# Two-layer transformer block with masked cross-attention, self-attention and expert feed-forward

A Trainium2 kernel in raw Bass, and a series of changes to it. Each change is traced through the code, then its result is given.

The kernel gives the tensor, scalar, vector, Pool and sync engines one instruction stream each and orders them with explicit semaphores. Matmul results go to named PSUM banks: `claim` takes the next bank of a ring and waits until the bank's previous tile is released, `filled` waits for the producer, and `taken` waits for the consumer's release. SBUF space is shared through `Room`, which hands out consecutive words of a larger tensor such as slots 10 to 15 of `PT`. Layer 0 adds its mask to the scores by matmuls into the score banks, and the score matmuls then accumulate on it. In self-attention, row maxima from the vector engine are split into two bf16 parts by Pool's `parts`, then transposed by the tensor engine and copied by the scalar engine.

## The inputs

The reference program's inputs, by name, type and shape:

~~~text
x: float32 [2, 512, 128]
ctx_768: float32 [2, 154, 96]
mask_1x1xSxS2_bk0: bool [1, 1, 512, 154]
L0_xattn_ln_gamma: float32 [128]
L0_xattn_ln_beta: float32 [128]
L0_xattn_Wq: float32 [128, 1024]
L0_xattn_Wkv: float32 [96, 2048]
L0_xattn_Wo: float32 [1024, 128]
L0_xattn_bo: float32 [128]
L0_ffn_gate_w: float32 [8, 128]
L0_ffn_up_w: float32 [8, 128, 128]
L0_ffn_up_b: float32 [8, 128]
L0_ffn_down_w: float32 [8, 128, 128]
L0_ffn_down_b: float32 [8, 128]
L0_ffn_sh_up_w: float32 [128, 128]
L0_ffn_sh_up_b: float32 [128]
L0_ffn_sh_down_w: float32 [128, 128]
L0_ffn_sh_down_b: float32 [128]
L1_xattn_Wq: float32 [128, 512]
L1_xattn_Wk: float32 [96, 512]
L1_xattn_Wv: float32 [96, 512]
L1_xattn_Wo: float32 [512, 128]
L1_xattn_bo: float32 [128]
L1_ffn_Wq: float32 [128, 128]
L1_ffn_Wk: float32 [128, 128]
L1_ffn_Wv: float32 [128, 128]
L1_ffn_Wo: float32 [128, 128]
L1_ffn_g1: float32 [128]
L1_ffn_b1: float32 [128]
L1_ffn_g2: float32 [128]
L1_ffn_b2: float32 [128]
L1_ffn_Wg: float32 [128, 8]
L1_ffn_W1: float32 [8, 128, 64]
L1_ffn_W2: float32 [8, 64, 128]
~~~

## The kernel

This version passes the check below. Parts that the changes do not touch are left out, as marked.

~~~python
import struct
from contextlib import ExitStack
import concourse.bass as bass
from concourse import mybir
F32 = mybir.dt.float32
BF16 = mybir.dt.bfloat16
U32 = mybir.dt.uint32
ALU = mybir.AluOpType
ACT = mybir.ActivationFunctionType
AX = mybir.AxisListType
P = 128
EPS = 1e-5
MINUS_ONES = struct.unpack("<f", bytes([0x80, 0xBF] * 2))[0]
BLOCKED = -float(2.0 ** 100)
def build(nc, t, out):
    B, S, D = t["x"].shape
    _, T, C = t["ctx_768"].shape
    QT = S // P
    R = T - P
    STRIP = 32
    G4 = 4
    DH = 64
    H0 = t["L0_xattn_Wq"].shape[1] // DH
    H1 = t["L1_xattn_Wq"].shape[1] // DH
    E = t["L0_ffn_up_w"].shape[0]
    HS, DS = 16, 8
    XSCALE = float(DH) ** -0.5
    SSCALE = float(DS) ** -0.5
    EH = t["L1_ffn_W1"].shape[2]
    CHUNKS = [(c, min(P, G4 * T - c), list(range(c // T, (min(c + P, G4 * T) - 1) // T + 1)))
              for c in range(0, G4 * T, P)]
    BLOCKS = [(k, h) for k, (_, _, hs) in enumerate(CHUNKS) for h in hs]
    FIRST = [BLOCKS.index((k, hs[0])) for k, (_, _, hs) in enumerate(CHUNKS)]
    assert (B, S, D, DH, QT) == (2, 512, 128, 64, 4) and R <= STRIP and HS * DS == D and 2 * EH == P
    ctx = ExitStack()
    with ctx:
        def sb(name, shape, dt=F32):
            return ctx.enter_context(nc.sbuf_tensor(name, shape, dt))
        def sem(name):
            return ctx.enter_context(nc.semaphore(name))
        class Room:
            def __init__(self, tensor):
                self.tensor, self.used = tensor, 0
            def take(self, n, dt=F32):
                v = self.tensor[:, self.used:self.used + n]
                self.used += n
                return v if dt is F32 else v.bitcast(dt)
        NPT = 16
        PT = sb("PT", [P, NPT, S])
        m = Room(PT[:, 10:NPT, :].rearrange("p c s -> p (c s)"))
        x = sb("x", [P, B, QT, D])
        OT_ = sb("OT", [P, (H0 // 2 + 1) * S])
        xh = sb("xh", [P, B, QT, D])
        xT = sb("xT", [P, B, S])
        ident = sb("ident", [P, P])
        identb = sb("identb", [P, P], BF16)
        swapb = sb("swapb", [P, P], BF16)
        rows = sb("rows", [16, P])
        cols = sb("cols", [P, 16])
        bo = sb("bo", [P, 3, D])
        mhalf = sb("mhalf", [P, 16])
        stats = sb("stats", [P, B, QT, 6])
        mv = sb("mv", [P, B, QT, 2])
        ve = sb("ve", [P, B, QT])
        rstd = sb("rstd", [P, B, QT])
        v2 = sb("v2", [P, B, QT])
        r2 = sb("r2", [P, B, QT])
        ctxm = m.take(B * C).rearrange("p (b c) -> p b c", b=B)
        ctxr = m.take(B * C).rearrange("p (b c) -> p b c", b=B)[0:STRIP]
        ctxT = m.take(B * G4 * T).rearrange("p (b r k) -> p b r k", b=B, r=G4)
        masku = m.take(QT * T // 2, mybir.dt.uint8).rearrange("p (w q k) -> p w q k", w=2, q=QT)
        maskb = m.take(QT * T, BF16).rearrange("p (w q k) -> p w q k", w=2, q=QT)
        Wqk = m.take(2 * D).rearrange("p (i d) -> p i d", i=2)
        maskf = OT_[:, 0:QT * T].rearrange("p (q k) -> p q k", q=QT)
        allow = sb("allow", [P, QT, 4])
        own = sb("own", [P, len(BLOCKS)])
        class Layer:
            pass
        xa = []
        for n, H in enumerate((H0, H1)):
            a = Layer()
            a.n, a.H, a.G = n, H, H // G4
# ... lines 83 to 101 left out
        OT = OT_[:, :].rearrange("p (c s) -> p c s", s=S)
        spare = sb("spare", [P, 2 * QT * G4 * DH])
        PQ_SLOTS = 6
# ... lines 105 to 148 left out
        TERMS = 6 * DS
        wide_v = QT * HS * STRIP
        m.used = xa[0].words - B * wide_v
        VS = [m.take(wide_v) for _ in range(B)]
        VS = [v.rearrange("p (q h d) -> p q h d", q=QT, h=HS) for v in VS]
        m = Room(spare)
        OS = m.take(2 * S).rearrange("p (i s) -> p i s", i=2)
        On = m.take(QT * HS * DS).rearrange("p (q h d) -> p q h d", q=QT, h=HS)
        zs = sb("zs", [P, 2, QT, G4])
        scratch = nc.dram_tensor("parts_scratch", [B, 2, 6, P, S], BF16).ap()
        pS = [ctx.enter_context(nc.psum_tensor(f"pS{i}", [P, 1024], F32)) for i in range(2)]
        pT = [ctx.enter_context(nc.psum_tensor(f"pT{i}", [P, 512], F32)) for i in range(2)]
        pC = [ctx.enter_context(nc.psum_tensor(f"pC{i}", [P, 512], F32)) for i in range(2)]
        BANK = {f"{r}{i}": b[i] for r, b in (("S", pS), ("T", pT), ("C", pC)) for i in range(2)}
        FULL = {n: sem(f"{n}_full") for n in BANK}
        FREE = {n: sem(f"{n}_free") for n in BANK}
        RING = {"S": ("S0", "S1"), "T": ("T0", "T1"), "C": ("C0", "C1"), "W": ("T0", "T1", "C1"), "A": ("C0",)}
        uses = {r: 0 for r in RING}
        turns = {n: 0 for n in BANK}
        at = {}
        W = {k: sem(f"ld_{k}") for k in ("x0", "x1", "ctx", "rows", "mask", "Wq0", "Wk0", "Wv0", "Wo0", "bo", "gate",
                                         "upw", "dnw", "Wq1", "Wk1", "Wv1", "Wo1", "Wg", "Ws", "W1", "W2")}
        ident_ready = sem("ident_ready")
        swap_ready = sem("swap_ready")
        consts = sem("consts")
        ctx_ready = sem("ctx_ready")
        ctx_pads = sem("ctx_pads")
        wv_pads = sem("wv_pads")
        p_ready = sem("p_ready")
        nm_ready = sem("nm_ready")
# ... lines 179 to 202 left out
        AHEAD = units[1].index((1, H1 // G4 - 1))
        PARKS = (3, 4)
        STACK_LOADS = 4
        def filled(eng, key):
            bank, turn = at[key]
            eng.wait_ge(FULL[bank], turn + 1)
            return BANK[bank]
        def freed(key):
            return FREE[at[key][0]]
        def taken(eng, key):
            eng.wait_ge(freed(key), at[key][1] + 1)
# ... lines 214 to 218 left out
        def _(pe):
            mm = nc.tensor.matmul
            tr = nc.tensor.transpose
            def claim(ring, key):
                bank = RING[ring][uses[ring] % len(RING[ring])]
                assert key not in at, key
                at[key] = (bank, turns[bank])
                if turns[bank]:
                    pe.wait_ge(FREE[bank], turns[bank])
                uses[ring] += 1
                turns[bank] += 1
                return BANK[bank]
            def warm(ring, count):
                bank = RING[ring][uses[ring] % len(RING[ring])]
                if turns[bank]:
                    pe.wait_ge(FREE[bank], turns[bank])
                for _ in range(count):
                    mm(BANK[bank][:, 0:S].rearrange("p (q k) -> p q k", q=QT), identb[:, :],
                       identb[:, :].unsqueeze(1).broadcast_to([P, QT, P]), start=True, stop=True)
            def full(key):
                return FULL[at[key][0]]
            def xt(stage, b, ring="C"):
                pe.wait_ge(xh_ready, stage * B + b + 1)
                ps = claim(ring, ("xT", stage, b))
                for q in range(QT):
                    last = tr(ps[:, q * P:(q + 1) * P], xh[:, b, q, :], ident[:, :])
                last.then_inc(full(("xT", stage, b)), 1)
# ... lines 246 to 260 left out
            def keysT(a):
# ... lines 262 to 265 left out
                for c in range(a.H // 2):
                    ps = claim("C", ("kT", n, c))
                    mm(ps[:, 0:B * T].rearrange("p (b k) -> p b k", b=B), a.Wk[:, c * P:(c + 1) * P],
                       ctxT[:, :, 0, :], start=True, stop=True).then_inc(full(("kT", n, c)), 1)
            def queries(a, u):
                n, uu = a.n, units[a.n]
# ... lines 272 to 278 left out
                for c in range(2):
                    ps = claim("T", ("q", n, u, c))
                    mm(ps[:, :], a.Wq[:, (2 * g + c) * P:(2 * g + c + 1) * P], xT[:, b, :],
                       start=True, stop=True).then_inc(full(("q", n, u, c)), 1)
            def context_values(a, b, ks):
                n = a.n
# ... lines 285 to 289 left out
                for k in ks:
# ... lines 291 to 293 left out
                    mm(o, ctxT[:, b, :, :].rearrange("c r k -> c (r k)")[:, c0:c0 + size],
                       wv[:, :, hs[0]:hs[-1] + 1, :], start=True, stop=True).then_inc(full(("v", n, b, k)), 1)
            def scores(a, u, q):
                n, uu = a.n, units[a.n]
                if u == len(uu):
                    return
                b, g = uu[u]
                if q == 0:
                    if n == 0 and u == 0:
                        pe.wait_ge(mask_ready, 1)
                        pe.wait_ge(swap_ready, 1)
                    for i in range(2):
                        taken(pe, ("kT", n, 2 * g + i))
                        taken(pe, ("q", n, u, i))
                ps = claim("S", ("s", n, u, q))
                if n == 0:
                    for w, one in enumerate((identb, swapb)):
                        for e in range(2):
                            r = slice(DH * e, DH * (e + 1))
                            mm(ps[:, 512 * e:512 * e + 2 * T].rearrange("p (j k) -> p j k", j=2),
                               one[r, :], maskb[r, w, q, :].unsqueeze(1).broadcast_to([DH, 2, T]),
                               start=(w == 0), stop=False, skip_group_check=True)
                for i in range(2):
                    for e in range(2):
                        r = slice(DH * e, DH * (e + 1))
                        last = mm(ps[:, 512 * e + T * i:512 * e + T * (i + 1)], a.QT[r, u % 2, i, q * P:(q + 1) * P],
                                  a.KT[r, 2 * g + i, b, :], start=(n == 1), stop=True, skip_group_check=True)
                last.then_inc(full(("s", n, u, q)), 1)
            def cross(a, ahead=None):
# ... lines 323 to 392 left out
            def gate(n, b, ring="C"):
                taken(pe, ("xT", 1 + 3 * n, b))
                if n == 0:
                    taken(pe, "gateT")
                else:
                    pe.wait_ge(W["Wg"], 16)
                ps = claim(ring, ("gate", n, b))
                for q in range(QT):
                    last = mm(ps[:, q * E:(q + 1) * E], xT[:, b, q * P:(q + 1) * P],
                              gateT[:, :] if n == 0 else Wg[:, :], start=True, stop=True)
                last.then_inc(full(("gate", n, b)), 1)
            def up(n, b, e):
                if e == 0:
                    pe.wait_ge(W["upw"] if n == 0 else W["W1"], 32 if n == 0 else 16)
                if n == 0:
                    ps = claim("T", ("up", n, b, e))
                    last = mm(ps[:, :], upw[:, e, :], xT[:, b, :], start=True, stop=True)
                else:
                    ps = claim("S", ("up", n, b, e))
                    for i in range(2):
                        w = W1[:, 4 * e + 2 * i:4 * e + 2 * i + 2, :].rearrange("p e h -> p (e h)")
                        last = mm(ps[:, S * i:S * (i + 1)], w, xT[:, b, :], start=True, stop=True)
                last.then_inc(full(("up", n, b, e)), 1)
            def weight_rows(n, b, ring="C"):
                pe.wait_ge(cparts_ready, B * n + b + 1)
                ps = claim(ring, ("cT", n, b))
                for q in range(QT):
                    last = tr(ps[0:3 * E, q * 64:(q + 1) * 64].bitcast(BF16),
                              cparts[:, b, q, :, :].rearrange("p a e -> p (a e)"), identb[:, :])
                last.then_inc(full(("cT", n, b)), 1)
                if n == 0:
                    ps = claim("C", ("combT", b))
                    for q in range(QT):
                        last = tr(ps[0:E, q * P:(q + 1) * P], comb[:, b, q, :], ident[:, :])
                    last.then_inc(full(("combT", b)), 1)
            def weights(n, b, e):
                taken(pe, ("cT", n, b))
                if (n, b, e) == (0, 0, 0):
                    pe.wait_ge(consts, 2)
                if n == 0:
                    ps = claim("T", ("cb", n, b, e))
                    last = mm(ps[:, :], selc[:, e, :], cT[:, b, :], start=True, stop=True)
                else:
                    ps = claim("S", ("cb", n, b, e))
                    for i in range(4):
                        last = mm(ps[EH * (i % 2):EH * (i % 2 + 1), S * (i // 2):S * (i // 2 + 1)],
                                  selc[:, 4 * e + i, 0:EH], cT[:, b, :], start=True, stop=True)
                last.then_inc(full(("cb", n, b, e)), 1)
            def downs(n, b, e, qs=range(QT)):
                first, last_e = (-2, E - 1) if n == 0 else (0, E // 2 - 1)
                if e == first and qs[0] == 0:
                    claim("S", ("dn", n, b))
                    pe.wait_ge(W["dnw"] if n == 0 else W["W2"], 48 if n == 0 else 16)
                ps = BANK[at[("dn", n, b)][0]]
                if e == -2:
                    taken(pe, ("combT", b))
                elif e == -1:
                    taken(pe, ("up", n, b, E))
                elif n == 0:
                    taken(pe, ("cb", n, b, e))
                else:
                    taken(pe, ("cb", n, b, e // 2))
                for q in qs:
                    t_ = slice(q * P, (q + 1) * P)
                    if e == -2:
                        h, w = combT[:, b, t_], dnb[:, :]
                    else:
                        k = e % (E + 1) if n == 0 else e
                        h, w = hidden(n, b)[:, k, t_], dnw[:, k, :] if n == 0 else W2[:, k, :]
                    last = mm(ps[:, q * D:(q + 1) * D], h, w, start=(e == first and q == 0),
                              stop=(e == last_e), skip_group_check=True)
                if e == last_e and qs[-1] == QT - 1:
                    last.then_inc(full(("dn", n, b)), 1)
            def ffn0():
# ... lines 467 to 477 left out
                for b in range(B):
                    downs(0, b, -2)
                    downs(0, b, -1)
                    for e in range(E):
# ... lines 482 to 488 left out
                        if b == 1 and e == 4:
                            xt(2, 0)
                        if b == 1 and e == 5:
                            queries(xa[1], 0)
                        if b == 1 and e == 7:
                            scores(xa[1], 0, 0)
            def ffn1_first(u, kt):
                u -= len(units[2]) - 3
                if (u, kt) == (0, 0):
                    xt(4, 0, "W")
                if (u, kt) == (0, 1):
                    gate(1, 0, "S")
                if (u, kt) == (0, 2):
                    up(1, 0, 0)
                if (u, kt) == (0, 3):
                    up(1, 0, 1)
                if (u, kt) == (1, 1):
                    weight_rows(1, 0, "W")
                if u == 1 and kt >= 2:
                    weights(1, 0, kt - 2)
                if u == 2:
                    downs(1, 0, kt, (0, 1))
            def ffn1_last():
                xt(4, 1)
                warm("C", 4)
                gate(1, 1)
                for e in range(2):
                    up(1, 1, e)
                warm("C", 8)
                weight_rows(1, 1)
                warm("C", 3)
                for e in range(2):
                    weights(1, 1, e)
                warm("C", 5)
                for e in range(E // 2):
                    downs(1, 1, e)
            def self_in(b):
                pe.wait_ge(W["Ws"], 64)
                pe.wait_ge(wqk_ready, 2)
                xt(3, b)
                taken(pe, ("xT", 3, b))
                for i in range(2):
                    ps = claim("C", ("qk", b, i))
                    mm(ps[:, :], Wqk[:, i, :], xT[:, b, :],
                       start=True, stop=True).then_inc(full(("qk", b, i)), 1)
                ps = claim("C", ("vs", b))
                for q in range(QT):
                    last = mm(ps[:, q * D:(q + 1) * D], xT[:, b, q * P:(q + 1) * P], Ws[:, 2, :],
                              start=True, stop=True)
                last.then_inc(full(("vs", b)), 1)
            def self_attention():
                uu, G = units[2], HS // G4
                pairs = iter([(u, k) for u in range(len(uu)) for k in range(8)])
                def score_pair():
                    u, k = next(pairs, (None, None))
                    if u is None:
                        return
                    b, g = uu[u]
                    if g == 0 and k == 0:
                        pe.wait_ge(stacked, 16 * STACK_LOADS * (b + 1))
                    q = k // 2
                    ps = claim("S", ("ss", u, k))
                    for i in range(2):
                        c, r = 2 * g + k % 2, slice(64 * i, 64 * i + TERMS)
                        last = mm(ps[:, 512 * i:512 * i + 512], stackq[b][r, c, q * P:(q + 1) * P],
                                  stackk[b][r, c, :], start=True, stop=True)
                    last.then_inc(full(("ss", u, k)), 1)
                def values(u, kt, pv):
                    b, g = uu[u]
                    taken(pe, ("sst", u, kt, G4 - 1))
                    for j in range(G4):
                        last = mm(pv[STRIP * j:STRIP * (j + 1), :], VS[b][:, kt, G4 * g + j, :],
                                  PT[:, (4 * kt + j) % NPT, :], start=(kt == 0), stop=(kt == QT - 1))
                    last.then_inc(full(("spv", u)) if kt == QT - 1 else p_used, 1)
                def maxima(u):
                    pe.wait_ge(mp_ready, u + 1)
                    ps = claim("W", ("smT", u))
                    for q in range(QT):
                        last = tr(ps[0:8, q * 64:(q + 1) * 64].bitcast(BF16),
                                  mparts[:, u % 2, q, :, :].rearrange("p a h -> p (a h)"), identb[:, :])
                    last.then_inc(full(("smT", u)), 1)
                def back(u):
                    taken(pe, ("spv", u))
                    ps = claim("A", ("sO", u))
                    for q in range(QT):
                        last = tr(ps[:, q * P:(q + 1) * P], OS[:, u % 2, q * P:(q + 1) * P], ident[:, :])
                    last.then_inc(full(("sO", u)), 1)
                def row_outT(b):
                    taken(pe, ("sO", b * G + G - 1))
                    ps = claim("W", ("onT", b))
                    for q in range(QT):
                        last = tr(ps[:, q * P:(q + 1) * P], On[:, q, :, :].rearrange("p h d -> p (h d)"), ident[:, :])
                    last.then_inc(full(("onT", b)), 1)
                def row_project(b):
                    taken(pe, ("onT", b))
                    ps = claim("S", ("sproj", b))
                    for q in range(QT):
                        last = mm(ps[:, q * D:(q + 1) * D], OT[:, b, q * P:(q + 1) * P], Ws[:, 3, :],
                                  start=True, stop=True)
                    last.then_inc(full(("sproj", b)), 1)
                warm("W", 20)
                for k in range(10):
                    score_pair()
                    if k:
                        warm("W", 3)
                maxima(0)
                warm("W", 6)
                self_in(1)
                for _ in range(2):
                    score_pair()
                warm("W", 6)
                for u in range(len(uu)):
                    b, g = uu[u]
                    if g == 0:
                        taken(pe, ("vs", b))
                    pe.wait_ge(mrow_ready, 16 * 4 * (u + 1))
                    for kt in range(QT):
                        for j in range(G4):
                            c, r = (G4 * g + j) // 2, slice(64 * (j % 2), 64 * (j % 2) + TERMS + 2)
                            ps = claim("W", ("sst", u, kt, j))
                            mm(ps[:, :], stackk[b][r, c, kt * P:(kt + 1) * P], stackq[b][r, c, :],
                               start=True, stop=True).then_inc(full(("sst", u, kt, j)), 1)
                            if j == 1:
                                score_pair()
# ... lines 613 to 647 left out
        def _(act):
            A = nc.scalar
            cp = A.copy
            def xt(stage, b):
                ps = filled(act, ("xT", stage, b))
                if stage in (0, 3, 4):
                    c = {0: 0, 3: 2, 4: 4}[stage]
                    if (stage, b) == (0, 0):
                        taken(act, "cols")
                    A.activation(xT[:, b, :], ps[:, :], ACT.Identity, bias=cols[:, c + 1:c + 2],
                                 scale=cols[:, c:c + 1]).then_inc(freed(("xT", stage, b)), 1)
                else:
                    cp(xT[:, b, :], ps[:, :]).then_inc(freed(("xT", stage, b)), 1)
# ... lines 661 to 685 left out
            def self_in(b):
                xt(3, b)
                for k in range(2):
                    for i in range(2):
                        if k == 0:
                            src = filled(act, ("qk", b, i))[:, :]
                            if b:
                                act.wait_ge(parked[i], 16 * PARKS[i])
                        else:
                            taken(act, ("qk", b, i))
                            src = qkr[:, i, :]
                        cp(qk[i][k], src).then_inc(rounded[i], 1)
                ps = filled(act, ("vs", b))
                act.wait_ge(vpads_ready, b + 1)
                cp(VS[b][:, :, :, 0:DS], ps[:, :].rearrange("p (q h d) -> p q h d", q=QT, h=HS))\
                    .then_inc(freed(("vs", b)), 1)
# ... lines 702 to 750 left out
            def gate(n, b):
                act.wait_ge(lg_ready, B * n + b + 1)
                A.activation(ex[:, b, :, :], ex[:, b, :, :], ACT.Exp).then_inc(ex_ready, 1)
            def up(n, b, e):
                ps = filled(act, ("up", n, b, e))
                if n == 0:
                    A.activation(hidden(n, b)[:, e, :], ps[:, :], ACT.Silu, bias=cols[:, 6 + e:7 + e]).then_inc(freed(("up", n, b, e)), 1)
                else:
                    A.activation(hidden(n, b)[:, 2 * e:2 * e + 2, :].rearrange("p e s -> p (e s)"), ps[:, :],
                                 ACT.Relu).then_inc(freed(("up", n, b, e)), 1)
            def weight_rows(n, b):
                ps = filled(act, ("cT", n, b))
                cp(cT[:, b, :], ps[0:3 * E, 0:256].bitcast(BF16)).then_inc(freed(("cT", n, b)), 1)
                if n == 0:
                    ps = filled(act, ("combT", b))
                    cp(combT[:, b, :], ps[0:E, :]).then_inc(freed(("combT", b)), 1)
# ... lines 767 to 788 left out
            def ffn1_last():
                xt(4, 1)
                gate(1, 1)
                for e in range(2):
                    up(1, 1, e)
                weight_rows(1, 1)
            def self_attention():
                uu, G = units[2], HS // G4
                def maxima(u):
                    ps = filled(act, ("smT", u))
                    if u >= 2:
                        act.wait_ge(mrow_ready, 16 * 4 * (u - 1))
                    cp(mT[:, u % 2, :], ps[0:8, 0:256].bitcast(BF16)).then_inc(freed(("smT", u)), 1)
                def back(u):
                    ps = filled(act, ("spv", u))
                    cp(OS[:, u % 2, :], ps[:, :]).then_inc(freed(("spv", u)), 1)
                def row_outT(b):
                    ps = filled(act, ("onT", b))
                    cp(OT[:, b, :], ps[:, :]).then_inc(freed(("onT", b)), 1)
                maxima(0)
                self_in(1)
# ... lines 810 to 831 left out
            act.dma_start(ctxr[0:R, :, :], t["ctx_768"][:, P:T, :].rearrange("b k c -> k b c")).then_inc(W["ctx"], 16)
            act.dma_start(xa[0].Wk[0:C, :], t["L0_xattn_Wkv"][:, 0:H0 * DH]).then_inc(W["Wk0"], 16)
            act.dma_start(xa[0].Wv[0:C, :], t["L0_xattn_Wkv"][:, H0 * DH:2 * H0 * DH]).then_inc(W["Wv0"], 16)
            ps = filled(act, "ctxT")
            rows_ = ps[0:C, 0:B * T].rearrange("c (b k) -> c b k", b=B)
            cp(ctxT[0:C, :, 0, :], rows_).then_inc(ctx_ready, 1)
            cp(ctxT[0:C, :, 1:G4, :], rows_.unsqueeze(2).broadcast_to([C, B, G4 - 1, T])).then_inc(freed("ctxT"), 1)
            keysT(xa[0])
            ps = filled(act, "cols")
# ... lines 841 to 849 left out
        def _(dve):
            V = nc.vector
            tt = V.tensor_tensor
            def seq(ins):
                link(dve, "dve", ins)
            def statistics(stage, b):
                src = y if stage == 4 else x
                if stage == 0:
                    dve.wait_ge(W[f"x{b}"], 16)
                for q in range(QT):
                    ins = V.bn_stats(stats[:, b, q, :], src[:, b, q, :])
                seq(ins)
                for q in range(QT):
                    ins = V.bn_aggr(mv[:, b, q, :], stats[:, b, q, :])
                ins.then_inc(stats_ready, 1)
# ... lines 865 to 877 left out
            def keysT(a, cs):
                for c in cs:
                    ps = filled(dve, ("kT", a.n, c))
                    V.tensor_scalar(a.KT[:, c, :, :].rearrange("p b k -> p (b k)"), ps[:, 0:B * T], XSCALE, None,
                                    ALU.mult).then_inc(freed(("kT", a.n, c)), 1)
            def queries(a, u):
                if u >= len(units[a.n]):
# ... lines 885 to 887 left out
            def context_values(a, b, ks):
                for k in ks:
                    c0, size, hs = CHUNKS[k]
                    ps = filled(dve, ("v", a.n, b, k))
                    v = ps[0:size, 0:a.G * len(hs) * DH].rearrange("p (g j d) -> p g j d", g=a.G, d=DH)
                    for j in range(len(hs)):
                        ins = V.tensor_scalar(a.VB[0:size, b, :, FIRST[k] + j, 0:DH], v[:, :, j, :],
                                              own[0:size, FIRST[k] + j:FIRST[k] + j + 1], None, ALU.mult)
                    ins.then_inc(freed(("v", a.n, b, k)), 1)
            def self_in(b):
                for k in range(2):
                    for i in range(2):
                        dve.wait_ge(rounded[i], 2 * b + k + 1)
                        if k == 0:
                            src = filled(dve, ("qk", b, i))[:, :]
                            tt(qkr[:, i, :], src, qk[i][0], ALU.subtract).then_inc(freed(("qk", b, i)), 1)
                        else:
                            if b:
                                dve.wait_ge(parked[i], 16 * PARKS[i])
                            tt(qk[i][2], qkr[:, i, :], qk[i][1], ALU.subtract).then_inc(thirds[i], 1)
            def maxima(a, u, q0, q1):
                n, uu = a.n, units[a.n]
                if u == len(uu):
                    return
                for q in range(q0, q1):
                    ps = filled(dve, ("s", n, u, q))
                    V.tensor_reduce(nm[:, u % 2, q, :],
                                    ps[:, :].rearrange("p (e k) -> p e k", e=2)[:, :, 0:2 * T].rearrange(
                                        "p e (i k) -> p i e k", i=2), AX.X, ALU.max, negate=True)\
                        .then_inc(nm_ready, 1)
            def cross(a, ahead=None):
# ... lines 919 to 923 left out
                def divide(u, q):
# ... lines 925 to 929 left out
                    o = pq(n, u, q).rearrange("p (j k) -> p j k", j=G4)
                    tt(o, o, r.unsqueeze(2).broadcast_to([P, G4, T]), ALU.mult).then_inc(p_ready, 1)
                def project(b):
                    dve.wait_ge(xb_ready, B * 2 * n + b + 1)
                    ps = filled(dve, ("proj", n, b))
                    row = x[:, b, :, :].rearrange("p q d -> p (q d)")
                    tt(row, ps[:, :], row, ALU.add).then_inc(freed(("proj", n, b)), 1)
                    taken(dve, ("proj", n, b))
                    statistics(2 * n + 1, b)
# ... lines 939 to 982 left out
            def logits(n, b):
# ... lines 984 to 987 left out
                seq(V.tensor_reduce(g1[:, b, :, 0], l, AX.X, ALU.max))
                tt(ex[:, b, :, :], l, g1[:, b, :, 0:1].broadcast_to([P, QT, E]), ALU.subtract).then_inc(lg_ready, 1)
            def gate(n, b):
                e_, z = ex[:, b, :, :], g1[:, b, :, 1:2]
# ... lines 992 to 1023 left out
                seq(V.tensor_copy(p2, r))
                tt(p3, r, p2, ALU.subtract).then_inc(cparts_ready, 1)
            def weights(n, b, e):
                ps = filled(dve, ("cb", n, b, e))
                if e == 0:
                    ups = E + 1 if n == 0 else 2
                    taken(dve, ("up", n, b, ups - 1))
                    taken(dve, ("up", n, b, ups - 2))
                h = hidden(n, b)[:, e, :] if n == 0 else \
                    hidden(n, b)[:, 2 * e:2 * e + 2, :].rearrange("p e s -> p (e s)")
                tt(h, h, ps[:, :], ALU.mult).then_inc(freed(("cb", n, b, e)), 1)
            def downs(n, b):
                dve.wait_ge(xb_ready, B * (1 + 2 * n) + b + 1)
                ps = filled(dve, ("dn", n, b))
                row = x[:, b, :, :].rearrange("p q d -> p (q d)")
                tt(row, row, ps[:, 0:S], ALU.add).then_inc(freed(("dn", n, b)), 1)
            def ffn0():
                logits(0, 0)
# ... lines 1042 to 1069 left out
            def ffn1_last():
                logits(1, 1)
                gate(1, 1)
                for e in range(2):
                    weights(1, 1, e)
                downs(1, 1)
            def self_attention():
                uu, G = units[2], HS // G4
                pairs = iter([(u, k) for u in range(len(uu)) for k in range(8)])
                def maxima(count):
                    for _ in range(count):
                        u, k = next(pairs, (None, None))
                        if u is None:
                            return
                        ps = filled(dve, ("ss", u, k))
                        j = 2 * (k % 2)
                        V.tensor_reduce(mx[:, u % 2, k // 2, j:j + 2], ps[:, :].rearrange("p (i k) -> p i k", i=2),
                                        AX.X, ALU.max).then_inc(freed(("ss", u, k)), 1)
                def back(u):
                    b, g = uu[u]
                    ps = filled(dve, ("sO", u))
                    v = ps[:, :].rearrange("p (q j d) -> p q j d", q=QT, j=G4)
                    z = zs[:, u % 2, :, :]
                    seq(V.reciprocal(z, v[:, :, :, DS]))
                    tt(On[:, :, G4 * g:G4 * (g + 1), :], v[:, :, :, 0:DS],
                       z.unsqueeze(3).broadcast_to([P, QT, G4, DS]), ALU.mult).then_inc(freed(("sO", u)), 1)
                def row_project(b):
                    ps = filled(dve, ("sproj", b))
                    row = y[:, b, :, :].rearrange("p q d -> p (q d)")
                    tt(row, ps[:, 0:S], row, ALU.add).then_inc(freed(("sproj", b)), 1)
                    taken(dve, ("sproj", b))
                    statistics(4, b)
                maxima(8)
                normalise(3, 1)
                maxima(2)
                self_in(1)
                maxima(2)
                for u in range(len(uu)):
                    b, g = uu[u]
                    for kt in range(QT):
                        maxima(1)
                        if kt == 0 and u:
                            back(u - 1)
                        maxima(1)
                        if u and g == 0 and kt == 2:
                            row_project(b - 1)
                        if u and g == 0 and kt == 3:
                            normalise(4, b - 1)
                        ffn1_first(u, kt)
                back(len(uu) - 1)
                row_project(B - 1)
                normalise(4, B - 1)
            seq(V.memset(ctxT[C:P, :, :, :], 0.0))
            V.memset(xa[0].Wk[C:P, :], 0.0).then_inc(ctx_pads, 1)
            statistics(0, 0)
            dve.wait_ge(W["mask"], 48)
            V.tensor_scalar(maskb[:, :, :, :], masku[:, :, :, :], -BLOCKED, BLOCKED, ALU.mult, ALU.add)\
                .then_inc(mask_ready, 1)
            seq(V.tensor_copy(maskf[:, :, :], masku[:, 0, :, :]))
            seq(V.tensor_reduce(allow[:, :, 0], maskf[:, :, :], AX.X, ALU.add))
            seq(V.reciprocal(allow[:, :, 1], allow[:, :, 0]))
            V.tensor_scalar(allow[:, :, 2], allow[:, :, 1], 0.0, None, ALU.mult).then_inc(allow_ready, 1)
            keysT(xa[0], (1, 3))
            normalise(0, 0)
            keysT(xa[0], (5, 7))
# ... lines 1135 to 1144 left out
        def _(pool):
            G = nc.gpsimd
            def seq(ins):
                link(pool, "pool", ins)
            for m in (ident, identb):
                seq(G.memset(m[:, :], 0.0))
            seq(G.affine_select(out=identb[:, :], in_=identb[:, :], compare_op=ALU.not_equal, fill=1.0, base=0,
                                pattern=[[-1, P]], channel_multiplier=1))
            G.affine_select(out=ident[:, :], in_=ident[:, :], compare_op=ALU.not_equal, fill=1.0, base=0,
                            pattern=[[-1, P]], channel_multiplier=1).then_inc(ident_ready, 1)
            pool.wait_ge(ident_ready, 1)
            G.memset(xa[0].Wv[C:P, :], 0.0).then_inc(wv_pads, 1)
            pool.wait_ge(wv_pads, 1)
            seq(G.memset(swapb[:, :], 0.0))
            seq(G.affine_select(out=swapb[:, :], in_=swapb[:, :], compare_op=ALU.not_equal, fill=1.0, base=DH,
                                pattern=[[-1, P]], channel_multiplier=1))
            G.affine_select(out=swapb[:, :], in_=swapb[:, :], compare_op=ALU.not_equal, fill=1.0, base=-DH,
                            pattern=[[-1, P]], channel_multiplier=1).then_inc(swap_ready, 1)
            pool.wait_ge(swap_ready, 1)
            seq(G.memset(mhalf[:, :], -0.5))
            seq(G.memset(own[:, :], 1.0))
            for i, (k, h) in enumerate(BLOCKS):
                c0 = CHUNKS[k][0]
                for base, sign in ((c0 - T * h, 1), (T * (h + 1) - 1 - c0, -1)):
                    if base >= (0 if sign > 0 else CHUNKS[k][1] - 1):
                        continue
                    seq(G.affine_select(out=own[:, i:i + 1], in_=own[:, i:i + 1], compare_op=ALU.is_ge, fill=0.0,
                                        base=base, pattern=[[0, 1]], channel_multiplier=sign))
            G.memset(v2[:, :, :], 0.0).then_inc(consts, 1)
            pool.wait_ge(consts, 1)
            def norm(stage, b):
                pool.wait_ge(stats_ready, B * stage + b + 1)
                half = mhalf[:, 0:QT]
                twice = stage in (0, 3)
# ... lines 1179 to 1190 left out
            def add_bias(stage, b):
                pool.wait_ge(xh_ready, B * stage + b + 1)
                if stage == 0 and b == 0:
                    pool.wait_ge(W["bo"], 48)
                o = x[:, b, :, :]
                if stage == 0:
                    pool.wait_ge(allow_ready, 1)
                    seq(G.tensor_tensor(o, o, allow[:, :, 2].unsqueeze(2).broadcast_to([P, QT, D]), ALU.add))
                G.tensor_tensor(o, o, bo[:, stage, :].unsqueeze(1).broadcast_to([P, QT, D]), ALU.add)\
                    .then_inc(xb_ready, 1)
            def expert_selections():
# ... lines 1202 to 1208 left out
                G.tensor_copy(iota[:, :], iotai[:, :]).then_inc(consts, 1)
                pool.wait_ge(consts, 2)
            norm(0, 0)
            norm(0, 1)
            pool.wait_ge(rstd_ready, B)
            for b in range(B):
                seq(G.memset(VS[b][:, :, :, DS:STRIP], 0.0))
                G.memset(VS[b][:, :, :, DS:DS + 1], 1.0).then_inc(vpads_ready, 1)
                pool.wait_ge(vpads_ready, b + 1)
            G.memset(xa[1].Wk[C:P, :], 0.0).then_inc(ctx_pads, 1)
            G.memset(xa[1].Wv[C:P, :], 0.0).then_inc(wv_pads, 1)
            pool.wait_ge(ctx_pads, 2)
            pool.wait_ge(wv_pads, 2)
            add_bias(0, 0)
            add_bias(0, 1)
            pool.wait_ge(xb_ready, B)
            expert_selections()
            pool.wait_ge(W["Ws"], 64)
            for i in range(2):
                G.tensor_copy(Wqk[:, i, :].rearrange("p (d par c) -> p c par d", d=DS, par=2),
                              Ws[:, i, :].rearrange("p (c par d) -> p c par d", par=2, d=DS)).then_inc(wqk_ready, 1)
                pool.wait_ge(wqk_ready, i + 1)
            for stage in (1, 2):
                for b in range(B):
                    norm(stage, b)
                    add_bias(stage, b)
            pool.wait_ge(xb_ready, 3 * B)
            for b in range(B):
                r = slice(32, 64)
                seq(G.memset(stackk[b][r, :, :].bitcast(F32), MINUS_ONES))
                r = slice(96, 128)
                G.memset(stackk[b][r, :, :].bitcast(F32), MINUS_ONES).then_inc(kpads_ready, 1)
                pool.wait_ge(kpads_ready, b + 1)
            def parts(u):
                taken(pool, ("ss", u, 7))
                m, r = mx[:, u % 2, :, :], mr[:, u % 2, :, :]
                hi, lo = (mparts[:, u % 2, :, a, :] for a in range(2))
                seq(G.tensor_copy(hi, m))
                seq(G.tensor_tensor(r, m, hi, ALU.subtract))
                G.tensor_copy(lo, r).then_inc(mp_ready, 1)
            norm(3, 0)
            norm(3, 1)
            pool.wait_ge(rstd_ready, 4 * B)
            per = len(units[2]) // B
            for b in range(B):
                for u in range(b * per + 2 * b, min((b + 1) * per + 2, B * per)):
                    parts(u)
                norm(4, b)
                pool.wait_ge(xh_ready, B * 4 + b + 1)
                G.tensor_tensor(x[:, b, :, :], x[:, b, :, :], y[:, b, :, :], ALU.add).then_inc(xb_ready, 1)
        @block.sync
        def _(sp):
            def load(dst, src, name):
                sp.dma_start(dst, src).then_inc(W[name], 16)
            def row(v):
                return v.rearrange("(a d) -> a d", a=1)
            load(x[:, 0, :, :], t["x"][0].rearrange("(q p) d -> p q d", p=P), "x0")
            mask = t["mask_1x1xSxS2_bk0"][0, 0].rearrange("(q p) k -> p q k", p=P)
            load(masku[:, 0, :, :], mask, "mask")
            for e in range(2):
                load(masku[DH * e:DH * (e + 1), 1, :, :], mask[DH * (1 - e):DH * (2 - e), :, :], "mask")
            for i, k in enumerate(("L0_xattn_ln_gamma", "L0_xattn_ln_beta", "L1_ffn_g1", "L1_ffn_b1",
                                   "L1_ffn_g2", "L1_ffn_b2")):
                load(rows[i:i + 1, :], row(t[k]), "rows")
            load(rows[6:14, :], t["L0_ffn_up_b"], "rows")
            load(rows[14:15, :], row(t["L0_ffn_sh_up_b"]), "rows")
            load(gwr[:, :], t["L0_ffn_gate_w"], "gate")
            load(xa[0].Wq[:, :], t["L0_xattn_Wq"], "Wq0")
            load(x[:, 1, :, :], t["x"][1].rearrange("(q p) d -> p q d", p=P), "x1")
            for i, k in enumerate(("L0_xattn_bo", "L0_ffn_sh_down_b", "L1_xattn_bo")):
# ... lines 1279 to 1329 left out
_INS = ["x", "ctx_768", "mask_1x1xSxS2_bk0", "L0_xattn_ln_gamma", "L0_xattn_ln_beta", "L0_xattn_Wq",
# ... lines 1331 to 1335 left out
def kernel(**inputs):
# ... lines 1337 to 1342 left out
    for name in _INS:
        a = _np.ascontiguousarray(inputs[name])
        arrays[f"in_{name}_dram"] = a
        aps[name] = nc.dram_tensor(f"in_{name}_dram", a.shape, _mybir.dt.from_np(a.dtype),
                                   kind="ExternalInput").ap()
    shape = inputs["x"].shape
    out = nc.dram_tensor("out_0_dram", shape, _mybir.dt.float32, kind="ExternalOutput").ap()
# ... lines 1350 to 1353 left out
~~~

## The check

Each version is built for the chip and then run in the instruction-level simulator with its race detector on. The run must end, and the outputs must be finite and agree with the reference within bounds. A version can fail by a data race (a PSUM bank conflict among them), a semaphore race, a deadlock, NaN or inf, wrong values, a read of memory that it has not written, or a refusal by the build. The simulator fills memory that was never written with NaN and refuses most reads of bytes that still belong to an earlier tile.

## Change 1, to the kernel above

~~~diff
--- before.py
+++ after.py
@@ -894,6 +894,12 @@
                         ins = V.tensor_scalar(a.VB[0:size, b, :, FIRST[k] + j, 0:DH], v[:, :, j, :],
                                               own[0:size, FIRST[k] + j:FIRST[k] + j + 1], None, ALU.mult)
                     ins.then_inc(freed(("v", a.n, b, k)), 1)
+            def parts(u):
+                m, r = mx[:, u % 2, :, :], mr[:, u % 2, :, :]
+                hi, lo = (mparts[:, u % 2, :, a, :] for a in range(2))
+                seq(V.tensor_copy(hi, m))
+                seq(tt(r, m, hi, ALU.subtract))
+                V.tensor_copy(lo, r).then_inc(mp_ready, 1)
             def self_in(b):
                 for k in range(2):
                     for i in range(2):
@@ -1085,6 +1091,9 @@
                         j = 2 * (k % 2)
                         V.tensor_reduce(mx[:, u % 2, k // 2, j:j + 2], ps[:, :].rearrange("p (i k) -> p i k", i=2),
                                         AX.X, ALU.max).then_inc(freed(("ss", u, k)), 1)
+                        if k == 7:
+                            taken(dve, ("ss", u, 7))
+                            parts(u)
                 def back(u):
                     b, g = uu[u]
                     ps = filled(dve, ("sO", u))
@@ -1101,16 +1110,14 @@
                     statistics(4, b)
                 maxima(8)
                 normalise(3, 1)
-                maxima(2)
+                maxima(4)
                 self_in(1)
-                maxima(2)
                 for u in range(len(uu)):
                     b, g = uu[u]
                     for kt in range(QT):
-                        maxima(1)
+                        maxima(2)
                         if kt == 0 and u:
                             back(u - 1)
-                        maxima(1)
                         if u and g == 0 and kt == 2:
                             row_project(b - 1)
                         if u and g == 0 and kt == 3:
~~~

The split of `mx` into `mparts` is added to the vector engine as `parts(u)`, run after the eighth reduction of a unit, and the vector engine's `maxima` calls are regrouped. Two things are to be checked: whether `mparts`, `mr` and `mp_ready` are each written by one engine only, and whether `maxima(4)` ahead of `self_in(1)` waits only for pairs that the tensor engine can issue by then.

Pool's loop still calls `parts(u)` for each unit: after `taken(pool, ("ss", u, 7))` it runs `seq(G.tensor_copy(hi, m))`, a subtraction into `mr` and the copy that increments `mp_ready`. The vector engine now writes the same `mparts` and `mr` slices. The release Pool awaits is incremented by the eighth `tensor_reduce`, which precedes the vector engine's own copy into `hi`. Pool's wait covers the reduction and not that copy, so in unit 0 the two writes of `mparts` are unordered. `mp_ready` also rises by 2 per unit where `pe.wait_ge(mp_ready, u + 1)` counts 1.

The tensor engine issues 10 pairs, `maxima(0)`, `self_in(1)`, then two more pairs. `maxima(4)` awaits those two before the vector engine's `self_in(1)`. In ring `C`'s two banks, the claim for `("vs", 1)` needs `("qk", 1, 0)` released, which that `self_in(1)` does. This second fault is a deadlock, but `parts(0)` runs inside `maxima(8)`, ahead of `maxima(4)`, so the data race is met first.

Verdict: it fails with a data race.

Result: the version failed with a data race.

~~~text
RaceCondition: Single-core race (core 0)
WRITE(mparts) without proper synchronization with prior op WRITE(mparts) which is DVE instruction #399, but this WRITE is only synchronized with DVE instructions through #398.
Prior Instruction I-4123 : DVE TensorCopy wait:S[S1_free]>=29 out=[dt.bfloat16@mparts_set:[[64, 128], [8, 4], [1, 4]]] in=[dt.float32@mx_set:[[32, 128], [1, 16]]]  update:S[dve_chain]++1
Current Instruction I-4658 :  PL TensorCopy wait:S[S1_free]>=29 out=[dt.bfloat16@mparts_set:[[64, 128], [8, 4], [1, 4]]] in=[dt.float32@mx_set:[[32, 128], [1, 16]]]  update:S[pool_chain]++1
~~~

## Change 2, to the kernel above

~~~diff
--- before.py
+++ after.py
@@ -54,7 +54,6 @@
         xT = sb("xT", [P, B, S])
         ident = sb("ident", [P, P])
         identb = sb("identb", [P, P], BF16)
-        swapb = sb("swapb", [P, P], BF16)
         rows = sb("rows", [16, P])
         cols = sb("cols", [P, 16])
         bo = sb("bo", [P, 3, D])
@@ -68,8 +67,8 @@
         ctxm = m.take(B * C).rearrange("p (b c) -> p b c", b=B)
         ctxr = m.take(B * C).rearrange("p (b c) -> p b c", b=B)[0:STRIP]
         ctxT = m.take(B * G4 * T).rearrange("p (b r k) -> p b r k", b=B, r=G4)
-        masku = m.take(QT * T // 2, mybir.dt.uint8).rearrange("p (w q k) -> p w q k", w=2, q=QT)
-        maskb = m.take(QT * T, BF16).rearrange("p (w q k) -> p w q k", w=2, q=QT)
+        masku = m.take(QT * T // 4, mybir.dt.uint8).rearrange("p (q k) -> p q k", q=QT)
+        maskb = m.take(QT * T // 2, BF16).rearrange("p (q k) -> p q k", q=QT)
         Wqk = m.take(2 * D).rearrange("p (i d) -> p i d", i=2)
         maskf = OT_[:, 0:QT * T].rearrange("p (q k) -> p q k", q=QT)
         allow = sb("allow", [P, QT, 4])
@@ -169,7 +168,6 @@
         W = {k: sem(f"ld_{k}") for k in ("x0", "x1", "ctx", "rows", "mask", "Wq0", "Wk0", "Wv0", "Wo0", "bo", "gate",
                                          "upw", "dnw", "Wq1", "Wk1", "Wv1", "Wo1", "Wg", "Ws", "W1", "W2")}
         ident_ready = sem("ident_ready")
-        swap_ready = sem("swap_ready")
         consts = sem("consts")
         ctx_ready = sem("ctx_ready")
         ctx_pads = sem("ctx_pads")
@@ -301,18 +299,16 @@
                 if q == 0:
                     if n == 0 and u == 0:
                         pe.wait_ge(mask_ready, 1)
-                        pe.wait_ge(swap_ready, 1)
                     for i in range(2):
                         taken(pe, ("kT", n, 2 * g + i))
                         taken(pe, ("q", n, u, i))
                 ps = claim("S", ("s", n, u, q))
                 if n == 0:
-                    for w, one in enumerate((identb, swapb)):
-                        for e in range(2):
-                            r = slice(DH * e, DH * (e + 1))
-                            mm(ps[:, 512 * e:512 * e + 2 * T].rearrange("p (j k) -> p j k", j=2),
-                               one[r, :], maskb[r, w, q, :].unsqueeze(1).broadcast_to([DH, 2, T]),
-                               start=(w == 0), stop=False, skip_group_check=True)
+                    for e, half in ((0, 0), (1, 1), (0, 1), (1, 0)):
+                        r = slice(DH * half, DH * (half + 1))
+                        mm(ps[:, 512 * e:512 * e + 2 * T].rearrange("p (j k) -> p j k", j=2),
+                           identb[r, :], maskb[r, q, :].unsqueeze(1).broadcast_to([DH, 2, T]),
+                           start=(e == half), stop=False, skip_group_check=True)
                 for i in range(2):
                     for e in range(2):
                         r = slice(DH * e, DH * (e + 1))
@@ -1122,10 +1118,10 @@
             seq(V.memset(ctxT[C:P, :, :, :], 0.0))
             V.memset(xa[0].Wk[C:P, :], 0.0).then_inc(ctx_pads, 1)
             statistics(0, 0)
-            dve.wait_ge(W["mask"], 48)
-            V.tensor_scalar(maskb[:, :, :, :], masku[:, :, :, :], -BLOCKED, BLOCKED, ALU.mult, ALU.add)\
+            dve.wait_ge(W["mask"], 16)
+            V.tensor_scalar(maskb[:, :, :], masku[:, :, :], -BLOCKED, BLOCKED, ALU.mult, ALU.add)\
                 .then_inc(mask_ready, 1)
-            seq(V.tensor_copy(maskf[:, :, :], masku[:, 0, :, :]))
+            seq(V.tensor_copy(maskf[:, :, :], masku[:, :, :]))
             seq(V.tensor_reduce(allow[:, :, 0], maskf[:, :, :], AX.X, ALU.add))
             seq(V.reciprocal(allow[:, :, 1], allow[:, :, 0]))
             V.tensor_scalar(allow[:, :, 2], allow[:, :, 1], 0.0, None, ALU.mult).then_inc(allow_ready, 1)
@@ -1155,12 +1151,6 @@
             pool.wait_ge(ident_ready, 1)
             G.memset(xa[0].Wv[C:P, :], 0.0).then_inc(wv_pads, 1)
             pool.wait_ge(wv_pads, 1)
-            seq(G.memset(swapb[:, :], 0.0))
-            seq(G.affine_select(out=swapb[:, :], in_=swapb[:, :], compare_op=ALU.not_equal, fill=1.0, base=DH,
-                                pattern=[[-1, P]], channel_multiplier=1))
-            G.affine_select(out=swapb[:, :], in_=swapb[:, :], compare_op=ALU.not_equal, fill=1.0, base=-DH,
-                            pattern=[[-1, P]], channel_multiplier=1).then_inc(swap_ready, 1)
-            pool.wait_ge(swap_ready, 1)
             seq(G.memset(mhalf[:, :], -0.5))
             seq(G.memset(own[:, :], 1.0))
             for i, (k, h) in enumerate(BLOCKS):
@@ -1263,10 +1253,7 @@
             def row(v):
                 return v.rearrange("(a d) -> a d", a=1)
             load(x[:, 0, :, :], t["x"][0].rearrange("(q p) d -> p q d", p=P), "x0")
-            mask = t["mask_1x1xSxS2_bk0"][0, 0].rearrange("(q p) k -> p q k", p=P)
-            load(masku[:, 0, :, :], mask, "mask")
-            for e in range(2):
-                load(masku[DH * e:DH * (e + 1), 1, :, :], mask[DH * (1 - e):DH * (2 - e), :, :], "mask")
+            load(masku[:, :, :], t["mask_1x1xSxS2_bk0"][0, 0].rearrange("(q p) k -> p q k", p=P), "mask")
             for i, k in enumerate(("L0_xattn_ln_gamma", "L0_xattn_ln_beta", "L1_ffn_g1", "L1_ffn_b1",
                                    "L1_ffn_g2", "L1_ffn_b2")):
                 load(rows[i:i + 1, :], row(t[k]), "rows")
~~~

The change drops `swapb` and the second mask copy, and adds the mask with four half-height matmuls of `identb` and `maskb` per score tile. Two things are to be checked: whether matmuls from different row halves never write one bank of `ps` at the same time, and whether `Wqk`, now lower in its `Room`, shares no bytes with data in use at the same time.

`ps` has 1024 fp32 columns, two banks of 512, and `e` selects the bank. The loop issues `(e, half)` as (0, 0), (1, 1), (0, 1), (1, 0). `r` starts the operands of half 0 at partition 0 and of half 1 at partition 64, so each half is its own row tile, and every output covers all 128 partitions. The first matmul writes bank 0 from row tile 0. The third writes the same `2 * T` columns of bank 0 from row tile 64, with no semaphore wait between them.

The Trainium skill, on its PSUM page, states that different row tiles cannot access one bank at the same time and that software has to synchronise them. The third matmul therefore races the first. The fourth conflicts with the second in bank 1, but is issued later.

`masku` now takes `T` words and `maskb` `2 * T`, so `Wqk` starts `3 * T` words lower. `take` advances `used` past each view, so `Wqk` begins where `maskb` ends and overlaps neither. The unordered writes of `ps` decide.

Verdict: it fails with a data race.

Result: the version failed with a data race.

~~~text
PsumBankConflict: PSUM bank conflict (core 0): PE WRITE(pS0) and the earlier PE WRITE(pS0) both use PSUM bank 0, partitions 0-31, and nothing orders them: the earlier instruction is PE instruction #27 and engine PE is only synchronized with PE instructions through #25. PSUM collision: two Tensor Engine matmuls from different row tiles (stationary operands at SBUF partitions 0 and 64, tiling mode 64x128) write the same PSUM bank quadrant (partitions 0-127 and 0-127) without ordering. The PE array runs different row tiles of one tiling mode concurrently; on trn2 this is NRT error 1004 (PSUM_COLLISION) at 4 or more fp32 columns per matmul and silently wrong sums at 1-2 columns. Order the two with a semaphore wait, or put them on different banks. (neuron-cc's scheduler fences such pairs, in a pass concourse does not run; Tile serializes the accesses to each PSUM bank.)
[cut]
~~~

## Change 3, to the kernel above

~~~diff
--- before.py
+++ after.py
@@ -68,8 +68,8 @@
         ctxm = m.take(B * C).rearrange("p (b c) -> p b c", b=B)
         ctxr = m.take(B * C).rearrange("p (b c) -> p b c", b=B)[0:STRIP]
         ctxT = m.take(B * G4 * T).rearrange("p (b r k) -> p b r k", b=B, r=G4)
-        masku = m.take(QT * T // 2, mybir.dt.uint8).rearrange("p (w q k) -> p w q k", w=2, q=QT)
-        maskb = m.take(QT * T, BF16).rearrange("p (w q k) -> p w q k", w=2, q=QT)
+        masku = m.take(QT * T // 4, mybir.dt.uint8).rearrange("p (q k) -> p q k", q=QT)
+        maskb = m.take(QT * T // 2, BF16).rearrange("p (q k) -> p q k", q=QT)
         Wqk = m.take(2 * D).rearrange("p (i d) -> p i d", i=2)
         maskf = OT_[:, 0:QT * T].rearrange("p (q k) -> p q k", q=QT)
         allow = sb("allow", [P, QT, 4])
@@ -169,7 +169,6 @@
         W = {k: sem(f"ld_{k}") for k in ("x0", "x1", "ctx", "rows", "mask", "Wq0", "Wk0", "Wv0", "Wo0", "bo", "gate",
                                          "upw", "dnw", "Wq1", "Wk1", "Wv1", "Wo1", "Wg", "Ws", "W1", "W2")}
         ident_ready = sem("ident_ready")
-        swap_ready = sem("swap_ready")
         consts = sem("consts")
         ctx_ready = sem("ctx_ready")
         ctx_pads = sem("ctx_pads")
@@ -301,18 +300,15 @@
                 if q == 0:
                     if n == 0 and u == 0:
                         pe.wait_ge(mask_ready, 1)
-                        pe.wait_ge(swap_ready, 1)
                     for i in range(2):
                         taken(pe, ("kT", n, 2 * g + i))
                         taken(pe, ("q", n, u, i))
                 ps = claim("S", ("s", n, u, q))
                 if n == 0:
-                    for w, one in enumerate((identb, swapb)):
-                        for e in range(2):
-                            r = slice(DH * e, DH * (e + 1))
-                            mm(ps[:, 512 * e:512 * e + 2 * T].rearrange("p (j k) -> p j k", j=2),
-                               one[r, :], maskb[r, w, q, :].unsqueeze(1).broadcast_to([DH, 2, T]),
-                               start=(w == 0), stop=False, skip_group_check=True)
+                    for e in range(2):
+                        mm(ps[:, 512 * e:512 * e + 2 * T].rearrange("p (j k) -> p j k", j=2),
+                           identb[:, :], maskb[:, q, :].unsqueeze(1).broadcast_to([P, 2, T]),
+                           start=True, stop=False, skip_group_check=True)
                 for i in range(2):
                     for e in range(2):
                         r = slice(DH * e, DH * (e + 1))
@@ -1122,10 +1118,10 @@
             seq(V.memset(ctxT[C:P, :, :, :], 0.0))
             V.memset(xa[0].Wk[C:P, :], 0.0).then_inc(ctx_pads, 1)
             statistics(0, 0)
-            dve.wait_ge(W["mask"], 48)
-            V.tensor_scalar(maskb[:, :, :, :], masku[:, :, :, :], -BLOCKED, BLOCKED, ALU.mult, ALU.add)\
+            dve.wait_ge(W["mask"], 16)
+            V.tensor_scalar(maskb[:, :, :], masku[:, :, :], -BLOCKED, BLOCKED, ALU.mult, ALU.add)\
                 .then_inc(mask_ready, 1)
-            seq(V.tensor_copy(maskf[:, :, :], masku[:, 0, :, :]))
+            seq(V.tensor_copy(maskf[:, :, :], masku[:, :, :]))
             seq(V.tensor_reduce(allow[:, :, 0], maskf[:, :, :], AX.X, ALU.add))
             seq(V.reciprocal(allow[:, :, 1], allow[:, :, 0]))
             V.tensor_scalar(allow[:, :, 2], allow[:, :, 1], 0.0, None, ALU.mult).then_inc(allow_ready, 1)
@@ -1155,12 +1151,6 @@
             pool.wait_ge(ident_ready, 1)
             G.memset(xa[0].Wv[C:P, :], 0.0).then_inc(wv_pads, 1)
             pool.wait_ge(wv_pads, 1)
-            seq(G.memset(swapb[:, :], 0.0))
-            seq(G.affine_select(out=swapb[:, :], in_=swapb[:, :], compare_op=ALU.not_equal, fill=1.0, base=DH,
-                                pattern=[[-1, P]], channel_multiplier=1))
-            G.affine_select(out=swapb[:, :], in_=swapb[:, :], compare_op=ALU.not_equal, fill=1.0, base=-DH,
-                            pattern=[[-1, P]], channel_multiplier=1).then_inc(swap_ready, 1)
-            pool.wait_ge(swap_ready, 1)
             seq(G.memset(mhalf[:, :], -0.5))
             seq(G.memset(own[:, :], 1.0))
             for i, (k, h) in enumerate(BLOCKS):
@@ -1263,10 +1253,7 @@
             def row(v):
                 return v.rearrange("(a d) -> a d", a=1)
             load(x[:, 0, :, :], t["x"][0].rearrange("(q p) d -> p q d", p=P), "x0")
-            mask = t["mask_1x1xSxS2_bk0"][0, 0].rearrange("(q p) k -> p q k", p=P)
-            load(masku[:, 0, :, :], mask, "mask")
-            for e in range(2):
-                load(masku[DH * e:DH * (e + 1), 1, :, :], mask[DH * (1 - e):DH * (2 - e), :, :], "mask")
+            load(masku[:, :, :], t["mask_1x1xSxS2_bk0"][0, 0].rearrange("(q p) k -> p q k", p=P), "mask")
             for i, k in enumerate(("L0_xattn_ln_gamma", "L0_xattn_ln_beta", "L1_ffn_g1", "L1_ffn_b1",
                                    "L1_ffn_g2", "L1_ffn_b2")):
                 load(rows[i:i + 1, :], row(t[k]), "rows")
~~~

The change keeps one copy of the mask and adds it with one full-height matmul of `identb` and `maskb` per bank, with no use of `swapb` or `swap_ready`. Two things are to be checked: whether `Wqk`, now lower in its `Room`, shares no bytes with data in use at the same time, and whether the later score matmuls add to the mask in each bank of `ps`.

With `QT` 4, `masku` takes `T` words and `maskb` `2 * T`, enough for `4 * T` uint8 and bf16 elements. `take` advances `used` past each view, so `Wqk`, `3 * T` words lower, begins where `maskb` ends. `pe.wait_ge(wqk_ready, 2)` orders Pool's two copies before the reads in `self_in`. `values` reads all 16 slots of `PT` behind `taken(pe, ("sst", u, kt, G4 - 1))`; those `sst` matmuls are issued after `self_in(1)`, the last reader of `Wqk`, and MATMULs complete in program order. The words change use after that read.

In bank `e`, one 128-row matmul of `identb` with `start=True` writes `maskb[p, q, :]` to partition `p` over `2 * T` columns and sets their bits; it clears that bank only. The layer 0 score matmuls have `start` false and cover columns `T * i` to `T * (i + 1)` for `i` 0 and 1, so they add. Rows 0-63 feed bank 0 and rows 64-127 bank 1, so no bank receives two row tiles of one tiling mode. One mask load gives 16 against the wait for 16. Without `swap_ready`, `identb` is still written in time: Pool writes it ahead of `ident`, which the transposes of `xt` read before any score matmul.

Verdict: it passes the check.

Result: the version passed the check.
